# A change to a kernel

A Trainium2 kernel in raw Bass. Each change is traced through the code before it is run; then its result is given, and at the end why.

## The inputs

The reference program's inputs, by name, type and shape:

~~~text
x: float32 [1250, 1024]
src: int32 [40000]
dst: int32 [40000]
L0_gnn_W1: float32 [1024, 1500]
L0_gnn_b1: float32 [1500]
L0_gnn_W2: float32 [1500, 1024]
L0_gnn_b2: float32 [1024]
L0_ffn_W: float32 [1024, 1024]
L0_ffn_Wp: float32 [256, 1024]
L0_ffn_bp: float32 [256]
L0_ffn_sim: float32 [256, 4]
L0_ffn_temp: float32 [1]
L0_ffn_Wd0: float32 [1, 1024]
L0_ffn_Wu0: float32 [1024, 1]
L0_ffn_Wd1: float32 [2, 1024]
L0_ffn_Wu1: float32 [1024, 2]
L0_ffn_Wd2: float32 [4, 1024]
L0_ffn_Wu2: float32 [1024, 4]
L0_ffn_Wd3: float32 [8, 1024]
L0_ffn_Wu3: float32 [1024, 8]
~~~

## The kernel

This version passes the check below. Parts that the changes do not touch are left out, as marked.

~~~python
from contextlib import ExitStack
from math import sqrt
import numpy as np
import concourse.bass as bass
from concourse import mybir
ALU = mybir.AluOpType
ACT = mybir.ActivationFunctionType
F32 = mybir.dt.float32
F16 = mybir.dt.float16
I32 = mybir.dt.int32
AX_X = mybir.AxisListType.X
P = 128
N = 1250
D = 1024
MID = 1500
E = 40000
PROJ = 256
RANKS = (1, 2, 4, 8)
NEXP = len(RANKS)
R = sum(RANKS)
PD = PROJ + R
CLAMP_MAX = float(np.log(1.0 / 0.01))
NT = -(-N // P)
FT = D // P
MT = -(-MID // P)
W = 16
NWIN = NT * P // W
SUP = 2 * W
NSUP = NT * P // SUP
SPT = P // SUP
KEYS = NT * W
NCH = -(-E // P)
CG = -(-NCH // P)
CROWS = CG * P
DSPLIT = [(0, 417), (417, 417), (834, 416)]
MIDP = MT * P
HALF = MIDP // 2
GP = 96
X_SCALE = 1024.0
T1_SCALE = 8.0
KG = 8
KRING = 32
SRING = 48
SLOTS = MT + 1
def rows(t, n):
    return min(P, n - t * P)
def window_slots():
    out = []
    for w in range(NWIN):
        u0, u1 = (min(1.0, sqrt(v * W / N)) for v in (w, w + 1))
        p = u1 - u0
        out.append(int(E * p + 5 * sqrt(E * p * (1 - p)) + P - 2) // P + 1)
    return out
WSLOTS = window_slots()
WFIRST = [sum(WSLOTS[:w]) for w in range(NWIN + 1)]
NSLOT = WFIRST[NWIN]
assert NSLOT <= 512
WBANKS = 3
NG = -(-NSLOT // KG)
NBLK = -(-NSLOT // P)
REST_SUPS = [u for u in range(NSUP) if P * max(WSLOTS[2 * u:2 * u + 2]) + 1 > 2048]
assert REST_SUPS == [0]
FSLOT = 24
FG = FSLOT // KG
NF = -(-NSLOT // FSLOT)
AHEAD = 2
def feature_pieces(i):
    out, c, end = [], i * FSLOT, min((i + 1) * FSLOT, NSLOT)
    while c < end:
        n = min(end - c, P - c % P)
        out.append((c // P, c % P, n, (c - i * FSLOT) * P))
        c += n
    return out
def by_step(pairs):
    out = {NG: []}
    for step, item in pairs:
        out.setdefault(min(step, NG), []).append(item)
    return out
def step_of(n):
    return NG - 1 - n // KG
def super_end(u):
    return step_of(WFIRST[2 * u])
def taken_before(u, by_vector):
    return sum(1 for v in range(u, NSUP) if (v % 2 == 0) == by_vector)
VECTOR_LATER, SCALAR_LATER = 4, 1
TAKE_V_AT = by_step((super_end(u) + VECTOR_LATER, u) for u in range(NSUP - 2, -1, -2))
TAKE_A_AT = by_step((super_end(u) + SCALAR_LATER, u) for u in range(NSUP - 1, -1, -2))
TAIL = 1
STATS_AT = by_step((2 + 2 * t, t) for t in range(NT))
POOL_LO = 4
BATCHES = ((8, 10), (6, 8), (4, 6), (2, 4), (1, 2))
DEG_AT = by_step((super_end(SPT * g) + 3, g) for g in range(NT - 1, 0, -1))
OUT_AT = by_step((super_end(SPT * g) + 4, g) for g in range(NT - 1, 0, -1))
HI_AT = by_step(zip((27, 29, 34, 36, 41, 43, 48, 50, 55), range(NT - 1, 0, -1)))
SQ_A = 4
SIM_LATER = 5
# ... lines 97 to 99 left out
def build(nc, x, src_rows, dst_rows, ranges, line, member, W1, b1, W2, b2, WT, WpdT, bp, simT, temp, WuT, out):
    with ExitStack() as ctx:
        def sb(name, shape, dt):
            return ctx.enter_context(nc.sbuf_tensor(name, shape, dt))
        def sem(name):
            return ctx.enter_context(nc.semaphore(name))
# ... lines 106 to 108 left out
        arena4 = sb("arena4", [P, 2 * NT * D], F16)
        class Carve:
            def __init__(self, arena, size):
                self.arena, self.at, self.size = arena, 0, size
            def take(self, n, dt=F16):
                words = n * (2 if dt != F16 else 1)
                v = self.arena[:, self.at:self.at + words]
                self.at += words
                assert self.at <= self.size, (self.at, self.size)
                return v if dt == F16 else v.bitcast(dt)
# ... lines 119 to 154 left out
        slot_key = c.take(NG * KG * 2).rearrange("p (s two) -> p s two", two=2)
        key_iota = c.take(KEYS)
        key_col = c.take(CROWS, F32)
        src_col = c.take(CROWS, F32)
        c = Carve(arena4, A4)
        chunk_up, chunk_down = (c.take(CROWS, F32) for _ in range(2))
        touch = [c.take(CROWS, F32) for _ in range(3)]
        src_i, dst_i, up_i, low_i, win_i, sq_i = (c.take(CROWS, I32).rearrange("p (j e) -> p j e", j=CG)
                                                  for _ in range(6))
        c = Carve(arena4, A4)
# ... lines 165 to 184 left out
        ident = sb("ident", [P, P], F32)
        ident16 = sb("ident16", [P, P], F16)
        minus16 = sb("minus16", [P, P], F16)
        ones = sb("ones", [P, P], F32)
# ... lines 189 to 198 left out
        def col(n):
            used_cols[0] += n
            assert used_cols[0] <= 176
            return cols[:, used_cols[0] - n:used_cols[0]]
# ... lines 203 to 210 left out
        def sm(n):
            used_small[0] += n
            assert used_small[0] <= 320
            return small[:, used_small[0] - n:used_small[0]]
# ... lines 215 to 222 left out
        Z_, G_ = B1_, T1_
        C_H, C_P, C_B, C_L = range(4)
# ... lines 225 to 228 left out
        psum = ctx.enter_context(nc.psum_tensor("psum", [P, 8 * 512], F32))
        bank = [psum[:, i * 512:(i + 1) * 512] for i in range(8)]
        score = [psum[:, i * 512:(i + 2) * 512] for i in (0, 4)]
        wbank = [bank[i] for i in (6, 2, 3)]
        rest_dram = nc.dram_tensor("adj_rest_dram", (P, NT * NT * P), F16, kind="Internal").ap()
        S = {}
        class Sems:
            def __getitem__(self, name):
                if name not in S:
                    S[name] = sem(name)
                return S[name]
        S_ = Sems()
# ... lines 241 to 246 left out
            def __init__(self, eng, s):
                self.eng, self.s, self.n = eng, S_[s], 0
            def __call__(self, ins):
                self.n += 1
                ins.then_inc(self.s, 1)
                self.eng.wait_ge(self.s, self.n)
# ... lines 253 to 267 left out
        at_buffer, before = [], []
# ... lines 269 to 275 left out
        def loaded(eng, i):
            b, number = at_buffer[i]
            eng.wait_ge(stage_in[b], 16 * number)
            return buffers[b]
        def stage_freed(eng, i):
            if loads[i][0] == "sq":
                eng.wait_ge(S_["stage_sq"], squares[i + 1])
            else:
                eng.wait_ge(S_["stage_lo"], i + 1 - squares[i + 1])
        def places(a, k, c0):
            if a == "W1":
                v = arena3[:, :].rearrange("p (s h k n) -> p s h k n", s=SLOTS, h=2, k=FT)
                q = slice(1 + c0 // P, 1 + (c0 + HALF) // P)
                return v[:, q, 0, k, :], v[:, q, 1, k, :], W1_
            if a == "W2":
                return w2_slot[k][:, 0, :], w2_slot[k][:, 1, :], W2_
            if a == "Wpd":
                return wpd_hi[:, k, :], wpd_lo[:, k, :], PD_
            return w_hi[:, k, :], w_lo[:, k, :], WW_
        def invert_root(eng, link, square, out, tmp, root=None):
            if root is None:
                link(eng.tensor_tensor(out, square, minus_half[:, 0:square.shape[1]], ALU.pow))
            else:
                link(eng.reciprocal(out, root))
            link(eng.tensor_tensor(tmp, out, out, ALU.mult))
            link(eng.tensor_tensor(tmp, tmp, square, ALU.mult))
            link(eng.tensor_scalar(tmp, tmp, -0.5, 1.5, ALU.mult, ALU.add))
            link(eng.tensor_tensor(out, out, tmp, ALU.mult))
        def factors(eng, link, g0, g1, root=None):
            c, tmp = slice(g0, g1), ntmp[:, 2 * (g0 < TAIL):2 * (g0 < TAIL) + g1 - g0]
            if root is not None:
                eng.tensor_scalar(root, root, 1.0, None, ALU.max)
            link(eng.tensor_scalar(degv[:, c], degv[:, c], 1.0, None, ALU.max))
            invert_root(eng, link, degv[:, c], isd[:, c], tmp, root)
            link(eng.tensor_tensor(xscale[:, c], isd[:, c], rstd[:, c], ALU.mult))
            link(eng.tensor_scalar(xscale[:, c], xscale[:, c], X_SCALE, None, ALU.mult))
            return eng.tensor_tensor(xbias[:, c], xscale[:, c], nmean[:, c], ALU.mult)
        def adj_window(u):
            return adj[:, :, bass.ds(u * SUP, SUP)].rearrange("p t (h d) -> p t h d", h=2)
        def rest_window(u):
            return adj_rest[:, :, bass.ds(u * SUP, SUP)].rearrange("p t (h d) -> p t h d", h=2)
        def window_of(b):
            return b[:, 0:2 * KEYS].rearrange("p (h t d) -> p t h d", h=2, t=NT)
        NCONST = 11
        block = ctx.enter_context(nc.Block())
        @block.sync
        def _(sp):
# ... lines 323 to 327 left out
            for t in range(NT):
                m = rows(t, N)
                sp.dma_start(x_raw[0:m, t, :], x[t * P:t * P + m, :]).then_inc(x_in[t], 16)
            def load(i):
                kind, a, k, c0, n = loads[i]
                b = at_buffer[i][0]
                if before[i] is not None:
                    stage_freed(sp, before[i])
                elif b >= 2:
                    sp.wait_ge(S_["o_mm"], NT)
                m = rows(k, nrows[a])
                sp.dma_start(buffers[b][0:m, 0:n], dram[a][k * P:k * P + m, c0:c0 + n])\
                    .then_inc(stage_in[b], 16)
            for i in range(2):
                load(i)
            sp.wait_ge(S_["feat_ones"], 1)
            sp.wait_ge(S_["flag_set"], 1)
            bad = sp.value_load(flag_i[0:1, 0:1], min_val=0, max_val=2 * NWIN)
            with sp.If(bad == 0):
                for q in range(NF):
# ... lines 348 to 357 left out
            for i in range(2, len(loads)):
                if i == second_x:
                    sp.wait_ge(S_["z_mm"], NT)
                    for t in range(NT):
                        m = rows(t, N)
                        sp.dma_start(x2[0:m, t, :], x[t * P:t * P + m, :]).then_inc(xr_in[t], 16)
                load(i)
        @block.gpsimd
        def _(gp):
            gp.memset(ident[:], 0.0).then_inc(S_["consts_z"], 1)
            gp.memset(ident16[:], 0.0).then_inc(S_["consts_z"], 1)
            gp.memset(minus16[:], 0.0).then_inc(S_["consts_z"], 1)
            gp.wait_ge(S_["consts_z"], 3)
            for m, v in ((ident, 1.0), (ident16, 1.0), (minus16, -1.0)):
                gp.affine_select(out=m[:], in_=m[:], compare_op=ALU.not_equal, fill=v, base=0,
                                 pattern=[[-1, P]], channel_multiplier=1).then_inc(S_["consts"], 1)
            for o, pattern, base, mult in ((win_edge[:], [[W, 2]], 0, W), (chunk_row[:], [[P, CG]], 0, 1),
                                           (chunk_up, [[1, CROWS]], 1, 0), (chunk_down, [[-1, CROWS]], CROWS, 0),
                                           (win_key[:], [[KEYS, NWIN]], 0, 0)):
                gp.iota(o, pattern, base=base, channel_multiplier=mult,
                        allow_small_or_imprecise_dtypes=True).then_inc(S_["consts"], 1)
            for o, v in ((zero16[:], 0.0), (ones16[:], 1.0), (ones[:], 1.0)):
                gp.memset(o, v).then_inc(S_["consts"], 1)
            gp.iota(key_iota, [[1, KEYS]], base=0, channel_multiplier=0,
                    allow_small_or_imprecise_dtypes=True).then_inc(S_["iota_made"], 1)
            gp.wait_ge(S_["cleared"], 6)
            gp.dma_start(b1c, b1).then_inc(S_["b1_in"], 16)
            gp.memset(feat_rows, 1.0).then_inc(S_["feat_ones"], 1)
            gp.wait_ge(S_["feat_ones"], 1)
            def source_lo(g):
                m = rows(g, N)
                gp.wait_ge(S_["xhi_made"], NT - g)
                gp.tensor_tensor(xs_lo[0:m, g, :], x_raw[0:m, g, :], xs_hi[0:m, g, :], ALU.subtract)\
                    .then_inc(S_["xlo_made"], 1)
            def invert_std(glink):
                gp.wait_ge(S_["bn_made"], NT)
                glink(gp.tensor_scalar(xss, xss, 1.0 / D, 1e-5, ALU.mult, ALU.add))
                invert_root(gp, glink, xss, rstd, xsum)
            def x_val(g):
                m = rows(g, N)
                gp.tensor_scalar(x_raw[0:m, g, :], x_raw[0:m, g, :], xscale[0:m, g:g + 1], xbias[0:m, g:g + 1],
                                 ALU.mult, ALU.add).then_inc(S_["xval_made"], 1)
            def sources(glink):
                invert_std(glink)
                lo = NT - 1
                for b0, b1 in BATCHES:
                    gp.wait_ge(S_["degree_out"], NT - b0)
                    glink(factors(gp, glink, b0, b1))
                    for g in range(b1 - 1, b0 - 1, -1):
                        x_val(g)
                    while lo >= max(b1, POOL_LO):
                        source_lo(lo)
                        lo -= 1
            rest_f32 = adj_rest.rearrange("p t d -> p (t d)").bitcast(F32)
            gp.memset(rest_f32, 0.0).then_inc(S_["rest_zero"], 1)
            gp.wait_ge(S_["flag_set"], 1)
            bad = gp.value_load(flag_i[0:1, 0:1], min_val=0, max_val=2 * NWIN)
            with gp.If(bad == 0):
                sources(Link(gp, "link_g"))
# ... lines 417 to 460 left out
        def _(dve):
            V = nc.vector
# ... lines 463 to 472 left out
            V.tensor_copy(ends16[:, 1, :], cmax).then_inc(S_["chunk_ends"], 1)
            link(V.tensor_scalar(low_i, src_i, P - 1, None, ALU.bitwise_and))
            V.tensor_tensor(sq_i, low_i, low_i, ALU.mult).then_inc(S_["sources_cut"], 1)
            dve.wait_ge(S_["consts"], NCONST)
            dve.wait_ge(S_["range_done"], 1)
# ... lines 478 to 506 left out
            def x_val(g):
                m = rows(g, N)
                V.tensor_scalar(x_raw[0:m, g, :], x_raw[0:m, g, :], xscale[0:m, g:g + 1], xbias[0:m, g:g + 1],
                                ALU.mult, ALU.add).then_inc(S_["xval_made_v"], 1)
            def source_lo(g):
                m = rows(g, N)
                dve.wait_ge(S_["xhi_made"], NT - g)
                V.tensor_tensor(xs_lo[0:m, g, :], x_raw[0:m, g, :], xs_hi[0:m, g, :], ALU.subtract)\
                    .then_inc(S_["xlo_made_v"], 1)
            def x_stats(t, link):
                m = rows(t, N)
                dve.wait_ge(x_in[t], 16)
                for j in range(2):
                    ins = V.bn_stats(stats[0:m, 6 * j:6 * j + 6], x_raw[0:m, t, j * 512:(j + 1) * 512])
                link(ins)
                link(V.bn_aggr(mv[0:m, :], stats[0:m, :].rearrange("p (a b) -> p a b", a=2)))
                V.tensor_scalar(nmean[0:m, t:t + 1], mv[0:m, 0:1], -1.0, None, ALU.mult)
                V.tensor_scalar(xss[0:m, t:t + 1], mv[0:m, 1:2], float(D), None, ALU.mult).then_inc(S_["bn_made"], 1)
            def isd_diagonals(q):
                j = 2 - q
                if q < 2:
                    dve.wait_ge(S_["xval_made"], NT - SPT * j)
                else:
                    dve.wait_ge(S_["bcast_made"], 1)
                for i in range(4 * j, min(4 * j + 4, NT)):
                    ins = V.tensor_scalar(val[:, q % 2, (i % 4) * P:(i % 4 + 1) * P], ident[:], isd[:, i:i + 1],
                                          None, ALU.mult)
                ins.then_inc(S_["diag_made"], 1)
            def short_path():
# ... lines 536 to 539 left out
                V.tensor_copy(slot_key[:, 0:NSLOT, :], bank[4][:, 0:NSLOT].unsqueeze(2).to_broadcast([P, NSLOT, 2]))\
                    .then_inc(S_["turned_used"], 1)
                iota_pairs = key_iota.rearrange("p (n two) -> p n two", two=2).unsqueeze(1)\
                    .to_broadcast([P, KG, KEYS // 2, 2])
                dve.wait_ge(S_["turned_used"], 1)
                def take(u):
                    dve.wait_ge(S_["win_done"], NSUP - u)
                    V.tensor_copy(adj_window(u), window_of(wbank[(NSUP - 1 - u) % WBANKS])).then_inc(S_["adj_v"], 1)
# ... lines 548 to 565 left out
            def long_path():
# ... lines 567 to 571 left out
                with dve.Fori(0, NWIN) as w:
                    with dve.Fori(0, NCH) as c:
                        dve.wait_ge(S_["slow_used"], w * NCH + c + 1)
                        V.tensor_scalar(src_hot[:, 0, :], key_iota[:, 0:P], src_col[:, bass.ds(c, 1)], None,
                                        ALU.is_equal)
                        V.tensor_scalar(key_hot[:, 0, 0, :], key_iota, win_key[:, bass.ds(w, 1)],
                                        key_col[:, bass.ds(c, 1)], ALU.add, ALU.is_equal)\
                            .then_inc(S_["slow_made"], 1)
                for t in range(NT):
# ... lines 581 to 585 left out
            dve.wait_ge(S_["iota_made"], 1)
            bad = dve.value_load(flag_i[0:1, 0:1], min_val=0, max_val=2 * NWIN)
            with dve.If(bad == 0):
                short_path()
# ... lines 590 to 616 left out
            def split_lo(i):
                kind, a, k, c0, n = loads[i]
                m = rows(k, nrows[a])
                dve.wait_ge(S_["stage_hi"], i + 1 - squares[i + 1])
                hi, lo, p = places(a, k, c0)
                src = buffers[at_buffer[i][0]][0:m, 0:n]
                if a == "W1":
                    src = src.rearrange("p (s n) -> p s n", n=P)
                V.scalar_tensor_tensor(lo[0:m], src, pw[0:m, p:p + 1], hi[0:m], ALU.mult, ALU.subtract)\
                    .then_inc(S_["stage_lo"], 1)
            def norms_ready(n):
                dve.wait_ge(S_["norm_done"], n)
            def t1_val(i):
                f, (n0, n) = i // 3, DSPLIT[i % 3]
                if i % 3 == 0:
                    dve.wait_ge(S_["t1_mm"], f + 1)
                if i == 0:
                    dve.wait_ge(S_["bcast_used"], 3)
                if i >= 2:
                    dve.wait_ge(S_["t1_lo"], i - 1)
                V.tensor_tensor(val[:, i % 2, 0:n], bank[3 * (f % 2) + i % 3][:, 0:n], row_bc[:, n0:n0 + n], ALU.mult)\
                    .then_inc(S_["t1_val"], 1)
            def t1_lo(i):
                f, (n0, n) = i // 3, DSPLIT[i % 3]
                dve.wait_ge(S_["t1_hi"], i + 1)
                V.tensor_tensor(t1T[1][:, f, n0:n0 + n], val[:, i % 2, 0:n], t1T[0][:, f, n0:n0 + n], ALU.subtract)\
                    .then_inc(S_["t1_lo"], 1)
# ... lines 644 to 729 left out
            def yT_lo_tile(t):
                m = rows(t, N)
                for j in range(2):
                    dve.wait_ge(S_["yt_hi"], 2 * t + j + 1)
                    V.tensor_tensor(yT_lo[:, 4 * j:4 * j + 4, t * P:t * P + m],
                                    bank[6 + j][:, :].rearrange("p (k d) -> p k d", k=4)[:, :, 0:m],
                                    yT_hi[:, 4 * j:4 * j + 4, t * P:t * P + m], ALU.subtract)\
                        .then_inc(S_["yt_lo"], 1)
# ... lines 738 to 754 left out
            def sim_products(t):
                m = rows(t, N)
                dve.wait_ge(S_["p_val"], t + 1)
                for e in range(NEXP):
                    if t:
                        dve.wait_ge(S_["dots_made"], NEXP * (t - 1) + e + 1)
                    V.tensor_tensor_reduce(out=scratch[0:m, e, :], in0=pr[0:m, t, :], in1=sim_bc[0:m, e, :],
                                           scale=1.0, scalar=0.0, op0=ALU.mult, op1=ALU.add,
                                           accum_out=dots[0:m, t, e:e + 1]).then_inc(S_["dots_made"], 1)
# ... lines 764 to 788 left out
            def each(v):
                return v.unsqueeze(2).to_broadcast([P, NT, NEXP])
# ... lines 791 to 819 left out
            def add_product(t, product, first):
# ... lines 821 to 828 left out
                for j in range(2):
# ... lines 830 to 837 left out
                    elif j == 1 or t == NT - 1:
                        ins.then_inc(S_["res_made"], 1)
            add_product(0, "b_mm", True)
            dve.wait_ge(S_["gt_mm"], 1)
            for j in range(2):
# ... lines 843 to 845 left out
            for t in range(NT):
                first, second = ("b_mm", "l_mm") if t < 2 else ("l_mm", "b_mm")
                if t:
                    add_product(t, first, True)
                add_product(t, second, False)
        @block.scalar
        def _(act):
            A = nc.scalar.activation
            link = Link(act, "link_a")
            last_note = [None]
            def note_free():
                if last_note[0]:
                    act.wait_ge(S_[last_note[0][0]], last_note[0][1])
            def noted(name, value):
                last_note[0] = (name, value)
            def square(i):
                kind, a, k, c0, n = loads[i]
                m = rows(k, nrows[a])
                ss = {"W1": w1_ss, "W2": w2_ss, "W": w_ss, "Wpd": wpd_ss}[a]
                q = 2 * k + c0 // HALF if a == "W1" else k
                src = loaded(act, i)
                note_free()
                A(junk[0:m, 0:n], src[0:m, 0:n], ACT.Square, accum_out=ss[0:m, q:q + 1])\
                    .then_inc(S_["stage_sq"], 1)
                noted("stage_sq", squares[i + 1])
            def add_up(q, v):
                note_free()
                last_note[0] = None
                return A(junk[:, 0:v.shape[1]], v, ACT.Copy, accum_out=sums[:, q:q + 1])
            def norm(n, q0, q1):
                act.wait_ge(S_["norm_sum"], n)
                A(norms[:, q0:q1], bank[7][:, 0:q1 - q0], ACT.Sqrt).then_inc(S_["norm_done"], 1)
            def split_hi(i):
                kind, a, k, c0, n = loads[i]
                m = rows(k, nrows[a])
                hi, lo, p = places(a, k, c0)
                src = loaded(act, i)[0:m, 0:n]
                if a == "W1":
                    src = src.rearrange("p (s n) -> p s n", n=P)
                A(hi[0:m], src, ACT.Copy, scale=pw[0:m, p:p + 1]).then_inc(S_["stage_hi"], 1)
            def degree_out(g):
                act.wait_ge(S_["deg_done"], NT - g)
                if g < TAIL:
                    A(last_root[:, g:g + 1], bank[7][:, g:g + 1], ACT.Sqrt)
                A(degv[:, g:g + 1], bank[7][:, g:g + 1], ACT.Copy).then_inc(S_["degree_out"], 1)
            def source_hi(g):
                m = rows(g, N)
                if g >= TAIL:
                    act.wait_ge(S_["xval_made"], NT - g)
                else:
                    act.wait_ge(S_["xval_made_v"], TAIL - g)
                A(xs_hi[0:m, g, :], x_raw[0:m, g, :], ACT.Copy).then_inc(S_["xhi_made"], 1)
            def take(u):
                act.wait_ge(S_["win_done"], NSUP - u)
                A(adj_window(u), window_of(wbank[(NSUP - 1 - u) % WBANKS]), ACT.Copy).then_inc(S_["adj_a"], 1)
            def take_rest(u, from_bank, number):
                act.wait_ge(S_["sub_done"], number)
                A(rest_window(u), window_of(from_bank), ACT.Copy).then_inc(S_["rest_made"], 1)
            act.wait_ge(S_["cleared"], 6)
            A(warm, eps_c, ACT.Sqrt)
            act.wait_ge(S_["sources_cut"], 1)
            A(feat[:, :, 2, :], low_i, ACT.Copy).then_inc(S_["feat_made"], 1)
            act.wait_ge(S_["sources_cut"], 2)
            A(feat[:, :, 1, :], src_low, ACT.Copy).then_inc(S_["feat_made"], 1)
            act.wait_ge(S_["dst_cut"], 1)
            A(keys[:, 1], win_i, ACT.Copy, scale=float(KEYS)).then_inc(S_["keys_ready"], 1)
            act.wait_ge(S_["flag_set"], 1)
            bad = act.value_load(flag_i[0:1, 0:1], min_val=0, max_val=2 * NWIN)
            with act.If(bad == 0):
                def source_hots(st):
                    n = min(KG, NSLOT - KG * (NG - 1 - st))
                    if st * KG >= SRING:
                        act.wait_ge(S_["key_used"], st - SRING // KG + 1)
                    act.wait_ge(S_["score_made"], st + 1)
                    q = KG * st % SRING
                    A(src_hot[:, q:q + n, :].rearrange("p s n -> p (s n)"), score[st % 2][:, 0:n * P], ACT.Relu)\
                        .then_inc(S_["src_made"], 1)
# ... lines 923 to 1016 left out
                    if i >= 2:
                        act.wait_ge(S_["h_lo"], i - 1)
                    A(val[0:m, i % 2, 0:n], bank[3 * (mt % 2) + j][0:m, 0:n], ACT.Relu, bias=b1s[0:m, mt:mt + 1],
                      scale=coef[0:m, C_H:C_H + 1]).then_inc(S_["h_val"], 1)
                    act.wait_ge(S_["h_val"], i + 1)
                    A(hT[0][0:m, mt, n0:n0 + n], val[0:m, i % 2, 0:n], ACT.Copy).then_inc(S_["h_hi"], 1)
                    act.wait_ge(S_["h_hi"], i + 1)
                    note_free()
                    A(junk[0:m, 0:n], hT[0][0:m, mt, n0:n0 + n], ACT.Square, accum_out=h_ss[0:m, i:i + 1])\
                        .then_inc(S_["h_sq"], 1)
                    noted("h_sq", i + 1)
                if mt < 6:
                    for k in (2 * mt, 2 * mt + 1):
                        square(s2[k])
                if mt == 5:
                    act.wait_ge(S_["stage_sq"], squares[s2[-1] + 1])
                    add_up(W2_, w2_ss).then_inc(S_["norm_in"], 1)
                    noted("norm_in", 3)
                if mt == 6:
                    norm(3, W2_, W2_ + 1)
                    act.wait_ge(S_["w2_scaled"], 1)
                for k in W2_AT.get(mt, ()):
                    act.wait_ge(S_["h_mm"], k)
                    split_hi(n2[k])
            act.wait_ge(S_["h_sq"], 3 * MT)
            add_up(H_, h_ss).then_inc(S_["norm_in"], 1)
            noted("norm_in", 4)
            norm(4, H_, H_ + 1)
            act.wait_ge(S_["z_coef"], 1)
            spd = [i for i, l in enumerate(loads) if l[0] == "sq" and l[1] == "Wpd"]
            sw = [i for i, l in enumerate(loads) if l[0] == "sq" and l[1] == "W"]
            for t in range(NT):
                m = rows(t, N)
                act.wait_ge(S_["z_mm"], t + 1)
                if t == 0:
                    act.wait_ge(S_["h_lo"], 3 * MT)
                for j in range(2):
                    i = 2 * t + j
                    if i >= 2:
                        act.wait_ge(S_["z_lo"], i - 1)
                    A(val[0:m, i % 2, :], bank[2 * (t % 3) + j][0:m, :], ACT.Copy, scale=zcoef[0:m, t:t + 1])\
                        .then_inc(S_["z_val"], 1)
                    act.wait_ge(S_["z_val"], i + 1)
                    A(z[0][0:m, t, j * 512:(j + 1) * 512], val[0:m, i % 2, :], ACT.Copy).then_inc(S_["z_hi"], 1)
                if t < 4:
                    for k in (2 * t, 2 * t + 1):
                        square(spd[k])
                for k in {4: (0, 1, 2), 5: (3, 4, 5), 6: (6, 7)}.get(t, ()):
                    square(sw[k])
                if t == 6:
                    act.wait_ge(S_["stage_sq"], squares[-1])
                    link(add_up(PD_, wpd_ss))
                    add_up(WW_, w_ss).then_inc(S_["norm_in"], 1)
                    noted("norm_in", 5)
            norm(5, PD_, WW_ + 1)
            act.wait_ge(S_["f_coef"], 1)
            def yT_hi_tile(t):
                m = rows(t, N)
                for j in range(2):
                    act.wait_ge(S_["yt_mm"], 2 * t + j + 1)
                    A(yT_hi[:, 4 * j:4 * j + 4, t * P:t * P + m],
                      bank[6 + j][:, :].rearrange("p (k d) -> p k d", k=4)[:, :, 0:m], ACT.Copy)\
                        .then_inc(S_["yt_hi"], 1)
            npd = [i for i, l in enumerate(loads) if l[0] == "split" and l[1] == "Wpd"]
            for t in range(NT):
                m = rows(t, N)
                act.wait_ge(S_["ln_var"], t + 1)
                A(lnr[0:m, 0:1], mv[0:m, 1:2], ACT.Sqrt, bias=eps_c[0:m, :]).then_inc(S_["ln_std"], 1)
                act.wait_ge(S_["ln_coef"], t + 1)
                if t == 0:
                    act.wait_ge(S_["z_lo"], 2 * NT)
                else:
                    act.wait_ge(S_["yt_mm"], 2 * t)
                A(val[0:m, :, :].rearrange("p a b -> p (a b)"), x2[0:m, t, :], ACT.Identity, bias=lnr[0:m, 3:4],
                  scale=lnr[0:m, 2:3]).then_inc(S_["y_made"], 1)
                if t >= 1:
                    yT_hi_tile(t - 1)
                if t < 4:
                    for k in (2 * t, 2 * t + 1):
                        split_hi(npd[k])
                if t == 4:
                    act.wait_ge(S_["sim_in"], 48)
                    note_free()
                    for e in range(NEXP):
                        link(A(junk[:, 0:PROJ], sim_bc[:, e, :], ACT.Square, accum_out=simss[:, e:e + 1]))
                    last_note[0] = None
                    A(simr, simss, ACT.Sqrt).then_inc(S_["sim_norm"], 1)
            yT_hi_tile(NT - 1)
            nw = [i for i, l in enumerate(loads) if l[0] == "split" and l[1] == "W"]
            act.wait_ge(S_["o_mm"], NT)
            for t in range(NT):
                m = rows(t, N)
                if t < FT // 2:
                    for k in (2 * t, 2 * t + 1):
                        split_hi(nw[k])
                act.wait_ge(S_["p_val"], t + 1)
                note_free()
                A(junk[0:m, 0:PROJ], pr[0:m, t, :], ACT.Square, accum_out=pss[0:m, t:t + 1])\
                    .then_inc(S_["p_sq"], 1)
                noted("p_sq", t + 1)
                if t == FT:
                    act.wait_ge(S_["wu_in"], 48)
                    note_free()
                    A(junk[0:R, 0:D], wu_raw[0:R, :], ACT.Square, accum_out=sums[0:R, WU_:WU_ + 1])\
                        .then_inc(S_["norm_in"], 1)
                    noted("norm_in", 6)
            norm(6, WU_, WU_ + 1)
            act.wait_ge(S_["p_sq"], NT)
            A(pnorm, pss, ACT.Sqrt).then_inc(S_["p_norm"], 1)
            A(tempe, tempv, ACT.Exp).then_inc(S_["temp_exp"], 1)
            act.wait_ge(S_["exp_in"], 1)
            A(ex, logit, ACT.Exp).then_inc(S_["exp_out"], 1)
        @block.tensor
        def _(pe):
            T = nc.tensor
            pe.wait_ge(S_["consts"], NCONST)
            pe.wait_ge(S_["chunk_ends"], 1)
            for k in range(2):
                for j in range(CG):
                    ins = T.matmul(bank[5 + k][0:NWIN, j * P:(j + 1) * P],
                                   ends16[:, k, j:j + 1].to_broadcast([P, NWIN]), ident16[:], start=True, stop=True)
            ins.then_inc(S_["range_done"], 1)
            pe.wait_ge(S_["member_in"], 16)
            pe.wait_ge(S_["start_made"], 1)
            T.matmul(bank[4][:, 0:NSLOT], start16[0:NWIN + 1, 0:1].to_broadcast([NWIN + 1, P]),
                     member_sb[0:NWIN + 1, 0:NSLOT], start=True, stop=True).then_inc(S_["slot_rows"], 1)
            pe.wait_ge(S_["range_cols"], 1)
            T.matmul(bank[7][0:1, 0:1], badc[0:NWIN, 0:1], ones[0:NWIN, 0:1], start=True, stop=True)\
                .then_inc(S_["flag_sum"], 1)
            def close_window(b, i, t):
                T.matmul(b[:, 0:2 * KEYS].rearrange("p (h c) -> p h c", h=2)[:, :, bass.ds(t * W, W)], ident16[:],
                         ident16[:, i * SUP:(i + 1) * SUP].rearrange("p (h d) -> p h d", h=2), start=False, stop=True,
                         skip_group_check=True).then_inc(S_["win_done"], 1)
            def subtract(u, b):
                T.matmul(b[:, 0:2 * KEYS].rearrange("p (h t d) -> p t h d", h=2, t=NT), minus16[:], adj_window(u),
                         start=False, stop=True, skip_group_check=True).then_inc(S_["sub_done"], 1)
            def taken(u):
                if taken_before(u, True):
                    pe.wait_ge(S_["adj_v"], taken_before(u, True))
                if taken_before(u, False):
                    pe.wait_ge(S_["adj_a"], taken_before(u, False))
            def degrees(g, parts):
                if g < NT - 1:
                    pe.wait_ge(S_["degree_out"], NT - 1 - g)
                for i, a in enumerate(parts):
                    for t in range(NT):
                        ins = T.matmul(bank[7][:, g:g + 1], a[:, t, g * P:(g + 1) * P], ones16[:, 0:1],
                                       start=(i == 0 and t == 0), stop=(i == len(parts) - 1 and t == NT - 1))
                ins.then_inc(S_["deg_done"], 1)
            def t1_part(f, t, js, first, last):
                m = rows(t, N)
                for p, xp in enumerate((xs_hi, xs_lo)):
                    for j in js:
                        n0, n = DSPLIT[j]
                        ins = T.matmul(bank[3 * (f % 2) + j][:, 0:n], xp[0:m, t, f * P:(f + 1) * P],
                                       adj[0:m, t, n0:n0 + n], start=(first and p == 0), stop=(last and p == 1),
                                       skip_group_check=True)
                return ins
            def sources_ready(t):
                if t >= POOL_LO:
                    pe.wait_ge(S_["xlo_made"], NT - t)
                else:
                    pe.wait_ge(S_["xlo_made_v"], POOL_LO - t)
            def broadcast(q):
                j = 2 - q
                pe.wait_ge(S_["diag_made"], q + 1)
                for i in range(4 * j, min(4 * j + 4, NT)):
                    k = (i % 4) * P
                    ins = T.matmul(bank[7 - q % 2][:, k:k + P], ones[:], val[:, q % 2, k:k + P], start=True, stop=True)
                ins.then_inc(S_["bcast_made"], 1)
            pe.wait_ge(S_["flag_set"], 1)
            bad = pe.value_load(flag_i[0:1, 0:1], min_val=0, max_val=2 * NWIN)
            with pe.If(bad == 0):
                def gather_features(b):
                    m = rows(b, NSLOT)
                    for j in range(CG):
                        ins = T.matmul(bank[b][0:m, 0:3 * P], pick_slot[:, j, b * P:b * P + m],
                                       feat[:, j].rearrange("p k e -> p (k e)"), start=(j == 0), stop=(j == CG - 1))
                    ins.then_inc(S_["feat_mm"], 1)
                feat_count = [0, 0]
                def scores(st):
                    g = NG - 1 - st
                    i = g // FG
                    q = NF - 1 - i
                    if st == 0 or g % FG == FG - 1:
                        feat_count[q % 2] += 3 * len(feature_pieces(i))
                        pe.wait_ge(feat_in[q % 2], 16 * feat_count[q % 2])
                    if st >= 2:
                        pe.wait_ge(S_["src_made"], st - 1)
                    elif st == 1:
                        pe.wait_ge(S_["turned_used"], 1)
                    for c in range(KG * g, min(KG * g + KG, NSLOT)):
                        k = c % KG * P
                        f = (c - i * FSLOT) * P
                        ins = T.matmul(score[st % 2][:, k:k + P], feat_rows[:, q % 2, f:f + P], line16[:],
                                       start=True, stop=True)
                    ins.then_inc(S_["score_made"], 1)
                pe.wait_ge(S_["feat_made"], 3)
                pe.wait_ge(S_["slots_picked"], 1)
                gather_features(0)
                pe.wait_ge(S_["keys_ready"], 2)
                for h in range(2):
                    for j in range(CG):
                        ins = T.matmul(bank[4][:, 0:NSLOT], keys[:, h, j, :], pick_slot[:, j, :],
                                       start=(h == 0 and j == 0), stop=False, skip_group_check=True)
                T.matmul(bank[4][:, 0:NSLOT], member_sb[0:NWIN + 1, NSLOT:NSLOT + 1].to_broadcast([NWIN + 1, P]),
                         member_sb[0:NWIN + 1, 0:NSLOT], start=False, stop=True, skip_group_check=True)\
                    .then_inc(S_["turned"], 1)
                for b in range(1, NBLK):
                    gather_features(b)
                pe.wait_ge(S_["line_in"], 16)
                pe.wait_ge(S_["feat_out"], NBLK)
                for st in range(AHEAD):
                    scores(st)
                for u in range(NSUP - 1, -1, -1):
                    b = wbank[(NSUP - 1 - u) % WBANKS]
                    if u + WBANKS < NSUP:
                        taken(u + WBANKS)
                    slots_of = [(h, n) for h in (1, 0) for n in range(WFIRST[2 * u + h + 1] - 1, WFIRST[2 * u + h] - 1, -1)]
                    for i, (h, n) in enumerate(slots_of):
                        st = step_of(n)
                        if n % KG == KG - 1 or n == NSLOT - 1:
                            if st + AHEAD < NG:
                                scores(st + AHEAD)
                            for g in DEG_AT.get(st, ()):
                                taken(SPT * g)
                                degrees(g, (adj,))
                            pe.wait_ge(S_["src_made"], st + 1)
                            pe.wait_ge(S_["key_made"], st + 1)
                        ins = T.matmul(b[:, h * KEYS:(h + 1) * KEYS], src_hot[:, KG * st % SRING + n % KG, :],
                                       key_hot[:, st % (KRING // KG), n % KG, :], start=(i == 0), stop=False,
                                       skip_group_check=True)
                        if n % KG == 0:
                            ins.then_inc(S_["key_used"], 1)
                    close_window(b, u % SPT, u // SPT)
                for g in DEG_AT[NG]:
                    taken(SPT * g)
                    degrees(g, (adj,))
                taken(2)
                for t in (9, 8):
                    sources_ready(t)
                    t1_part(0, t, (1, 2), t == 9, False)
                taken(0)
                subtract(0, wbank[(NSUP - 1) % WBANKS])
                for t in (9, 8):
                    t1_part(0, t, (0,), t == 9, False)
                for t in (7, 6):
                    sources_ready(t)
                    t1_part(0, t, (0, 1, 2), False, False)
                pe.wait_ge(S_["rest_zero"], 1)
                pe.wait_ge(S_["rest_made"], len(REST_SUPS))
                degrees(0, (adj, adj_rest))
            with pe.Else():
                pe.wait_ge(S_["feat_made"], 3)
                pe.wait_ge(S_["keys_ready"], 2)
                pe.wait_ge(S_["slots_picked"], 1)
                for i, parts in enumerate(((keys[:, 0], keys[:, 1]), (feat[:, :, 2],))):
                    for j in range(CG):
                        for h, v in enumerate(parts):
                            ins = T.matmul(bank[4 + i][:, j * P:(j + 1) * P], v[:, j, :], ident16[:],
                                           start=(h == 0), stop=(h == len(parts) - 1))
                    ins.then_inc(S_["turned"], 1)
                pe.sem_inc(S_["slow_used"], 1)
                def slow_windows(g):
                    for j in range(SPT):
                        u = SPT * g + j
                        T.matmul(bank[j][:, 0:W], ident16[:], zero16[:, 0:W], start=True, stop=False,
                                 skip_group_check=True)
                        for h in range(2):
                            with pe.Fori(0, NCH) as c:
                                pe.wait_ge(S_["slow_made"], (2 * u + h) * NCH + c + 1)
                                T.matmul(bank[j][:, h * KEYS:(h + 1) * KEYS], src_hot[:, 0, :], key_hot[:, 0, 0, :],
                                         start=False, stop=True, skip_group_check=True).then_inc(S_["slow_used"], 1)
                        close_window(bank[j], j, g)
                        pe.wait_ge(S_["slow_taken"], u + 1)
                        subtract(u, bank[j])
                slow_windows(0)
                with pe.Fori(1, NT) as g:
                    pe.wait_ge(S_["rest_made"], SPT * g)
                    slow_windows(g)
                pe.wait_ge(S_["rest_made"], NSUP)
                for g in range(NT - 1, -1, -1):
                    degrees(g, (adj, adj_rest))
                for t in range(NT - 1, 5, -1):
                    sources_ready(t)
                    t1_part(0, t, (0, 1, 2), t == 9, False)
            def norm_mm(n, q0, q1):
                pe.wait_ge(S_["norm_in"], n)
                if n == 1:
                    pe.wait_ge(S_["bcast_used"], 3)
                else:
                    pe.wait_ge(S_["norm_done"], n - 1)
                T.matmul(bank[7][:, 0:q1 - q0], ones[:], sums[:, q0:q1], start=True, stop=True)\
                    .then_inc(S_["norm_sum"], 1)
            def t1_rest(f):
                with pe.If(big > 0):
                    for t in range(NT):
                        m = rows(t, N)
                        for xp in (xs_hi, xs_lo):
                            for j, (n0, n) in enumerate(DSPLIT):
                                T.matmul(bank[3 * (f % 2) + j][:, 0:n], xp[0:m, t, f * P:(f + 1) * P],
                                         adj_rest[0:m, t, n0:n0 + n], start=False, stop=False, skip_group_check=True)
            for t in (5, 4):
                sources_ready(t)
                t1_part(0, t, (0, 1, 2), False, False)
            pe.wait_ge(S_["degree_out"], NT)
            broadcast(0)
            for t in (3, 2):
                sources_ready(t)
                t1_part(0, t, (0, 1, 2), False, False)
            pe.wait_ge(S_["big_col"], 1)
            T.matmul(bank[6][0:1, 0:1], bigc[:, 0:1], ones[:, 0:1], start=True, stop=True).then_inc(S_["big_sum"], 1)
            sources_ready(1)
            t1_part(0, 1, (0, 1, 2), False, False)
            for t in range(NT - 1, 4, -1):
                t1_part(1, t, (0, 1, 2), t == NT - 1, False)
            pe.wait_ge(S_["big_set"], 1)
            big = pe.value_load(flag_i[0:1, 1:2], min_val=0, max_val=P)
            broadcast(1)
            t1_rest(0)
            sources_ready(0)
            t1_part(0, 0, (0, 1, 2), False, True).then_inc(S_["t1_mm"], 1)
            pe.wait_ge(S_["bcast_used"], 1)
            broadcast(2)
            for t in range(4, 0, -1):
                t1_part(1, t, (0, 1, 2), False, False)
            t1_rest(1)
            t1_part(1, 0, (0, 1, 2), False, True).then_inc(S_["t1_mm"], 1)
            for f in range(2, FT):
                pe.wait_ge(S_["t1_val"], 3 * (f - 1))
                for t in range(NT - 1, -1, -1):
                    if t == 0:
                        t1_rest(f)
                    ins = t1_part(f, t, (0, 1, 2), t == NT - 1, t == 0)
                ins.then_inc(S_["t1_mm"], 1)
                if f == 3:
                    norm_mm(1, W1_, B1_ + 1)
            for mt in range(MT):
                m = rows(mt, MID)
                if mt < 2:
                    pe.wait_ge(S_["t1_val"], 3 * (FT - 1 + mt))
                else:
                    pe.wait_ge(S_["h_val"], 3 * (mt - 1))
                for k in range(FT):
                    if mt == 0:
                        pe.wait_ge(S_["t1_lo"], 3 * (k + 1))
                        pe.wait_ge(S_["stage_lo"], 2 * (k + 1))
                    for q, (wp, tp) in enumerate(((0, 0), (0, 1), (1, 0))):
                        for j, (n0, n) in enumerate(DSPLIT):
                            ins = T.matmul(bank[3 * (mt % 2) + j][0:m, 0:n], w1_slot[mt][:, wp, k, 0:m],
                                           t1T[tp][:, k, n0:n0 + n], start=(k == 0 and q == 0),
                                           stop=(k == FT - 1 and q == 2))
                ins.then_inc(S_["h_mm"], 1)
                if mt == 0:
                    norm_mm(2, T1_, T1_ + 1)
                if mt == 6:
                    norm_mm(3, W2_, W2_ + 1)
            for t in range(NT):
                m = rows(t, N)
                if t < 3:
                    pe.wait_ge(S_["h_val"], 3 * (MT - 1 + min(t, 1)))
                else:
                    pe.wait_ge(S_["z_val"], 2 * (t - 2))
                for k in range(MT):
                    K = rows(k, MID)
                    if t == 0:
                        pe.wait_ge(S_["h_lo"], 3 * (k + 1))
                        pe.wait_ge(S_["stage_lo"], 2 * FT + k + 1)
                    for q, (hp, wp) in enumerate(((0, 0), (0, 1), (1, 0))):
                        for j in range(2):
                            ins = T.matmul(bank[2 * (t % 3) + j][0:m, :], hT[hp][0:K, k, t * P:t * P + m],
                                           w2_slot[k][0:K, wp, j * 512:(j + 1) * 512], start=(k == 0 and q == 0),
                                           stop=(k == MT - 1 and q == 2))
                ins.then_inc(S_["z_mm"], 1)
                if t == 0:
                    norm_mm(4, H_, H_ + 1)
                if t == 8:
                    norm_mm(5, PD_, WW_ + 1)
            def turn(t):
                m = rows(t, N)
                pe.wait_ge(S_["y_made"], t + 1)
                if t == 0:
                    pe.wait_ge(S_["norm_done"], 5)
                for j in range(2):
                    if t >= 1:
                        pe.wait_ge(S_["yt_lo"], 2 * (t - 1) + j + 1)
                    for i in range(4):
                        k = 4 * j + i
                        ins = T.transpose(bank[6 + j][:, i * P:i * P + m], val[0:m, k // 4, i * P:(i + 1) * P],
                                          ident[0:m, 0:m])
                    ins.then_inc(S_["yt_mm"], 1)
            def conv2(t, s, a, first, last):
                m, K = rows(t, N), rows(s, N)
                for p in range(2):
                    for j in range(2):
                        ins = T.matmul(bank[2 * ((t + 1) % 3) + j][0:m, :], a[0:K, s, t * P:t * P + m],
                                       z[p][0:K, s, j * 512:(j + 1) * 512], start=(first and p == 0),
                                       stop=(last and p == 1), skip_group_check=True)
                return ins
            for t in range(NT):
                if t < 3:
# ... lines 1418 to 1432 left out
            def project(t):
                m = rows(t, N)
                b = bank[(t + 4) % 6]
                pe.wait_ge(S_["x2_done"], min(NT, 8 + t // 2))
                if t >= 6:
                    pe.wait_ge(S_["p_used"], t - 5)
                pe.wait_ge(S_["yt_lo"], 2 * t + 2)
                for k in range(FT):
                    for q, (yp, wp) in enumerate(((yT_hi, wpd_hi), (yT_hi, wpd_lo), (yT_lo, wpd_hi))):
                        ins = T.matmul(b[0:m, 0:PD], yp[:, k, t * P:t * P + m], wp[:, k, :],
                                       start=(k == 0 and q == 0), stop=(k == FT - 1 and q == 2))
                ins.then_inc(S_["p_mm"], 1)
# ... lines 1445 to 1471 left out
            def low_rank(t):
                m = rows(t, N)
                q0 = 4 * ((t + 1) % 2)
                if t >= 4:
                    pe.wait_ge(S_["res_half"], 2 * (t - 1))
                elif t >= 2:
                    pe.wait_ge(S_["res_made"], t - 1)
                for j in range(2):
                    ins = T.matmul(bank[q0 + 2 + j][0:m, :], gT[0:GP, t, 0:m], wu[0:GP, j * 512:(j + 1) * 512],
                                   start=True, stop=True)
                ins.then_inc(S_["l_mm"], 1)
            base(0)
# ... lines 1484 to 1487 left out
            for i in range(NT):
                ins = T.transpose(bank[6 + i // 5][:, :].bitcast(F16)[0:GP, (i % 5) * P:(i % 5 + 1) * P],
                                  g_rows[:, i, :], ident16[:])
            ins.then_inc(S_["gt_mm"], 1)
            pe.wait_ge(S_["gt_made"], 1)
# ... lines 1493 to 1498 left out
def square_line():
    l = np.arange(P)
    out = np.zeros((P, P), np.float16)
    out[0], out[1], out[2], out[3], out[4] = -1, -1, 2 * l, -(l * l // 16 * 16), 1 - l * l % 16
    return out
def slot_members():
    out = np.zeros((NWIN + 1, NSLOT + 1), np.float16)
    out[:NWIN, NSLOT] = -KEYS * np.arange(NWIN)
    for w in range(NWIN):
        out[w, WFIRST[w]:WFIRST[w + 1]] = 1
        out[NWIN, WFIRST[w]:WFIRST[w + 1]] = np.arange(WSLOTS[w])
    return out
def kernel(**inputs):
# ... lines 1512 to 1534 left out
    args = [nc.dram_tensor("in_" + k, v.shape, mybir.dt.from_np(v.dtype), kind="ExternalInput").ap()
            for k, v in arrays.items()]
    o = nc.dram_tensor("out", (N, D), F32, kind="ExternalOutput").ap()
# ... lines 1538 to 1541 left out
~~~

## The check

Each version is built for the chip and then run in the instruction-level simulator with its race detector on. The run must end, and the outputs must be finite and agree with the reference within bounds. A version can fail by a data race, a semaphore race, a deadlock, NaN or inf, wrong values, a read of memory that it has not written, or a refusal by the build. The simulator fills memory that was never written with NaN and refuses most reads of bytes that still belong to an earlier tile.

## Change 1, to the kernel above

~~~diff
--- before.py
+++ after.py
@@ -1214,6 +1214,10 @@
                 pe.wait_ge(S_["feat_made"], 3)
                 pe.wait_ge(S_["slots_picked"], 1)
                 gather_features(0)
+                regs = [pe.alloc_register(f"off{i}") for i in range(2)]
+                pe.load(regs, low_i[0:1, 0, 0:2])
+                vals = [pe.snap(r, min_val=0, max_val=127) for r in regs]
+                T.matmul(psum[:, bass.ds(vals[0] + 3072, 160)], ident16[:], key_iota, start=True, stop=True, skip_group_check=True)
                 pe.wait_ge(S_["keys_ready"], 2)
                 for h in range(2):
                     for j in range(CG):
~~~

### Trace

1. The diff has one hunk, in the PE short path, after `gather_features(0)` and before `keys_ready`.
   - Two PE registers are allocated, and `pe.load` fills them from `low_i[0:1, 0, 0:2]` (SBUF, I32, partition 0).
   - Both registers are snapped with bounds 0..127; only `vals[0]` is used.
   - A matmul writes `psum[:, vals[0]+3072 : +160]` from `ident16` and `key_iota`, start and stop set. No semaphore is added or incremented.

2. Shapes and bounds. KEYS = NT*W = 10*16 = 160, so `key_iota` is [128,160] F16, `ident16` is [128,128] F16 and the output is [128,160] F32. Bank 6 covers columns 3072..3583. Offset 0 gives 3072..3231, offset 64 gives 3136..3295, and offset 127 gives 3199..3358. Every case lies inside bank 6 and below 512 columns. The operands are legal: TensorE reads SBUF and writes PSUM.

3. Is the snapped bound true? `low_i` is `src_i & (P - 1)`, so each value is 0..127. The two loaded elements match the two registers.

4. Is `low_i` written before PE loads it? DVE runs `link(V.tensor_scalar(low_i, ...))`, which waits for its completion, then increments `sources_cut`. ACT waits `sources_cut` 1, copies `low_i` into `feat` and increments `feat_made`. PE has waited `feat_made` 3. If that count needs all three producers, the write is ordered. The third producer is in left-out lines, but two of the increments are ACT's, and three cannot be reached without the shown ones unless the hidden part adds more than one. `low_i` sits in arena4 from A4, which a later carve reuses; that carve is left out, so a later overwrite cannot be decided here.

5. Does bank 6 hold live data? The range matmuls wrote `bank[5 + k]`, k = 0, 1, on partitions 0..NWIN-1 (NWIN = 80). PE then waited `range_cols` and `flag_set`, whose DVE side is left out; those names belong to consumers of that result. `gather_features` writes bank b for b < NBLK, at most 4, so banks 0..3. The scores use banks 0, 1 and 4, 5. The first window uses `wbank[0]`, which is bank 6.

6. Does the extra result leak into the first window? For u = 39 the first matmul (i = 0, h = 1) has start=True. The Trainium skill's PSUM page states that such a matmul clears the written bits of the whole 2 KiB bank over the quadrants it writes, here all four. Columns 0..159 (h = 0) then overwrite on their first start=False matmul. PE matmuls complete in program order, so the stray values vanish.

7. Who writes `key_iota`, and what orders PE after it? GpSimd issues `gp.iota(key_iota, ...)` with `.then_inc(S_["iota_made"], 1)`. PE's early wait is `consts` at NCONST = 11. The increments there are 3 affine_selects + 5 iotas + 3 memsets = 11, all issued before the `key_iota` instruction. Reaching 11 therefore says nothing about `key_iota`.

8. Could another wait carry that order? PE's waits before the new matmul are `consts`, `chunk_ends`, `member_in`, `start_made`, `range_cols`, `flag_set`, `feat_made` and `slots_picked`. ACT's printed waits up to its branch are `cleared`, `sources_cut`, `dst_cut` and `flag_set`; none comes from GpSimd after the iota. GpSimd's later signals are `b1_in`, `feat_ones` and `rest_zero`; SP takes `feat_ones`, which reaches PE through `feat_in`, in `scores`.

9. DVE waits `iota_made` only just before its own `value_load` and branch. `slots_picked` is waited in both PE branches, which fits an increment before DVE's branch and so before that wait; its line is left out. In the original code PE needs nothing from `key_iota` directly: DVE builds `key_hot` and PE waits `key_made`. The new matmul is the first PE read of it, and no printed edge covers it.

10. Forecast. Shape, bank and accumulation bits hold. The `low_i` load looks ordered at its write and open at its reuse. The first fault expected is PE reading `key_iota` with nothing ordering it after GpSimd's iota, which a race detector reports even if the iota finishes early in time. The remaining doubt is a left-out wait on `iota_made` before `slots_picked`.

Verdict before the run: it fails with a data race (chance of passing: 20 in 100).

### Result

The version failed with a data race.

~~~text
RaceCondition: Single-core race (core 0)
READ(arena4) without proper synchronization with prior op WRITE(arena4) which is Pool instruction #20, but this READ is only synchronized with Pool instructions through #19.
Prior Instruction I-402 :  PL Iota out=[dt.float16@arena4_set+17690:[[20480, 128], [1, 160]]] pattern=[[1, 160]] base=0 channel_multiplier=0  update:S[iota_made]++1
Current Instruction I-3552 :  PE Matmult out=[dt.float32@psum_set:R[PE_tmp_3550][[4096, 128], [1, 160]]] in=[dt.float16@arena4_set+17690:[[20480, 128], [1, 160]], dt.float16@ident16_set:[[128, 128], [1, 128]]] start_tensor_calc=True stop_tensor_calc=True tile_size=(128, 128) tile_position=(0, 0) 
~~~

## Trying a fix

Steps 7 to 9 found it: Pool instruction #20 is I-402, the iota that writes `key_iota` and increments `iota_made`; I-3552 is the added matmul reading it, ordered only through Pool #19. PE needs a wait for `iota_made` at 1 before that matmul.

~~~diff
--- before.py
+++ after.py
@@ -1218,4 +1218,5 @@
                 pe.load(regs, low_i[0:1, 0, 0:2])
                 vals = [pe.snap(r, min_val=0, max_val=127) for r in regs]
+                pe.wait_ge(S_["iota_made"], 1)
                 T.matmul(psum[:, bass.ds(vals[0] + 3072, 160)], ident16[:], key_iota, start=True, stop=True, skip_group_check=True)
                 pe.wait_ge(S_["keys_ready"], 2)
~~~

The wait orders PE after the iota's completion. GpSimd issues that iota without needing anything from this PE branch, so no cycle arises, and the count of 1 is the one DVE already uses. Bank 6 is cleared again by the first window's start matmul. What remains is the load of `low_i`: its arena4 bytes are carved again in left-out lines, and a later writer there is likely ordered behind PE's `turned`. Chance of passing: 85 in 100.

The patched version passed the check.

The pass confirms that one wait for `iota_made` closes the reported race; the patched version was not run on a chip. It cures the fault and keeps the whole change. PE's later work in this branch can no longer overlap an unfinished iota. The wait could also stand beside `feat_made`. The forecast's ordering of a later `low_i` writer behind `turned` guesses at left-out lines; the run reports no race there but does not show which edge orders it.

## Why change 1 failed

The deciding rule, from the message and the code, is that a read of what another engine wrote needs a wait chain to its writer's own increment or to a later one that implies it. Before the change, DVE's wait for the iota and PE's wait for `key_made` protected the indirect use.

The Trainium skill's architecture overview says engines synchronize only through semaphores, so stale bytes are possible on a chip. Neither version was run on one.

The trace in hindsight. The trace's forecast was right, and steps 7 to 9 decided it. One sentence of step 8 is false as written: "GpSimd's later signals are `b1_in`, `feat_ones` and `rest_zero`" leaves out those of its short path, `link_g`, `xval_made` and `xlo_made`. The slip is harmless, because the only one of these that PE is seen to await is `xlo_made`, in `sources_ready`, after the new matmul. Steps 4, 5 and 9 leaned on left-out lines; the message settles the doubt that steps 9 and 10 left open. The patched version keeps the load of `low_i` and the bank 6 write, and the check reports no fault in either, so the reuse that step 4 left open raised no race.

To carry over. When an added instruction reads a buffer that its engine did not read before, find the semaphore that the buffer's own writer increments, or a later increment that implies that write, and follow it to that engine; a constants count reached earlier does not cover a write issued after it.
